# A change to a kernel

A Trainium2 kernel in raw Bass. Each change is traced through the code before it is run; then its result is given, and at the end why.

## The inputs

From the reference program:

~~~python
kernel_name = 'mk_gnn_preln_d2_gnn_r8_095f28'
~~~

The reference program's inputs, by name, type and shape:

~~~text
x: float32 [6250, 512]
src: int32 [100000]
dst: int32 [100000]
L0_gnn_W_l: float32 [512, 512]
L0_gnn_b_l: float32 [512]
L0_gnn_W_r: float32 [512, 512]
L0_gnn_gamma: float32 [512]
L0_gnn_beta: float32 [512]
L1_gnn_virt_h: float32 [1, 512]
L1_gnn_virt_edge_index: int32 [2, 1]
L1_gnn_Wq: float32 [512, 512]
L1_gnn_Wk: float32 [512, 512]
L1_gnn_Wv: float32 [512, 512]
L1_gnn_bn_gamma: float32 [512]
L1_gnn_bn_beta: float32 [512]
~~~

## The kernel

This version passes the check below. Parts that the changes do not touch are left out, as marked.

~~~python
from contextlib import ExitStack
import concourse.bass as bass
from concourse import mybir
F32 = mybir.dt.float32
F32R = mybir.dt.float32r
I32 = mybir.dt.int32
I16 = mybir.dt.int16
ALU = mybir.AluOpType
ACT = mybir.ActivationFunctionType
AX = mybir.AxisListType.X
ds = bass.ds
P = 128
EPS = 1e-5
HEADS = 8
def build(nc, x, src, dst, W_l, b_l, W_r, gamma0, beta0, Wq, Wk, Wv, gamma1, beta1, out):
    N, D = x.shape
    E = src.shape[0]
    DH = D // HEADS
    KC = D // P
    WINDOWS = -(-N // P)
    LAST = N - (WINDOWS - 1) * P
    WIDTH = D + HEADS
    G = 2
    GE = G * P
    GROUPS = -(-E // GE)
    U = 8
    H = U // 2
    ITERS = -(-(GROUPS + WINDOWS - 1) // U)
    STEPS = ITERS * U
    TCH = -(-(STEPS + U) // P)
    TS = TCH * P
# ... lines 32 to 37 left out
    assert WINDOWS * WIDTH < 1 << 15 and N <= OUTSIDE and WINDOWS == 2 * PAIRS + 1 == NB * FOURS + 1 and TS <= 512 and GROUPS <= 512 and D == 512
# ... lines 39 to 46 left out
    def sb(ctx, name, shape, dt=F32):
        return ctx.enter_context(nc.sbuf_tensor(name, shape, dt))
    def pb(ctx, name, shape):
        return ctx.enter_context(nc.psum_tensor(name, shape, F32))
    life = ExitStack()
    def sem(name):
        return life.enter_context(nc.semaphore(name))
    def sems(name, n):
        return [sem(f"{name}{k}") for k in range(n)]
    with life:
        sums = sb(life, "sums", [P, WINDOWS * WIDTH])
# ... lines 58 to 62 left out
        par_t = sb(life, "par_t", [1, TS], I16)
        new_t = sb(life, "new_t", [1, TS], I16)
        zero = sb(life, "zero", [1, D], F32R)
        ident = sb(life, "ident", [P, P])
        ones = sb(life, "ones", [P, P])
        lane = sb(life, "lane", [P, P])
        alone_count = sem("alone_count")
        def alone(eng):
            eng.sem_inc(alone_count, 1)
        def window(w, width=D):
            return sums[:, ds(w * WIDTH, width)]
# ... lines 74 to 78 left out
        def prepare():
            with ExitStack() as ctx:
# ... lines 81 to 85 left out
                before = sb(ctx, "before", [P, GROUPS])
# ... lines 87 to 101 left out
                ps_f = pb(ctx, "ps_f", [P, 512])
                ps_b = pb(ctx, "ps_b", [P, 512])
                ps_c = pb(ctx, "ps_c", [P, 512])
                ps_t = [pb(ctx, f"ps_t{k}", [P, 512]) for k in range(2)]
                filled, padded, got_first = sem("filled"), sem("padded"), sem("got_first")
                made, const = sem("made"), sem("const")
                first_f, first_b, counted = sem("first_f"), sem("first_b"), sem("counted")
                summed_b, table_row, cols_ps, cols_sb = sem("summed_b"), sem("table_row"), sem("cols_ps"), sem("cols_sb")
                rows_got, masked, turned, stored = sem("rows_got"), sem("masked"), sem("turned"), sem("stored")
                chain = sem("chain")
                @nc_block()
                def _(block):
# ... lines 114 to 127 left out
                    def _(pool):
# ... lines 129 to 131 left out
                        nc.gpsimd.memset(ones[:, :], 1.0).then_inc(const, 1)
# ... lines 133 to 148 left out
                    def _(pe):
                        pe.wait_ge(const, 6)
                        pe.wait_ge(first_f, 1)
                        nc.tensor.matmul(ps_f[:, 0:GROUPS], ones[0:1, :], first[0:1, :], start=True, stop=True).then_inc(first_b, 1)
                        pe.wait_ge(counted, 1)
                        nc.tensor.matmul(ps_b[:, 0:TS], ones[0:WINDOWS - 1, :], passed[0:WINDOWS - 1, :],
                                         start=True, stop=True).then_inc(summed_b, 1)
                        pe.wait_ge(table_row, 1)
                        for k, row in enumerate((grp_c, win)):
                            for c in range(TCH):
                                last = nc.tensor.matmul(ps_c[:, 2 * (k * TCH + c):2 * (k * TCH + c) + 1],
                                                        row[0:1, c * P:(c + 1) * P], ones[0:1, 0:1], start=True, stop=True)
                        last.then_inc(cols_ps, 1)
                        for n, (table, c) in enumerate((t, c) for t in range(2) for c in range(TCH)):
# ... lines 163 to 167 left out
                            for g in range(G):
                                last = nc.tensor.transpose(ps_t[n % 2][:, g * P:(g + 1) * P],
                                                           given[:, g * P:(g + 1) * P], ident[:, :])
                            last.then_inc(turned, 1)
                    @block.vector
                    def _(dve):
                        done = [0]
                        def then(ins):
                            done[0] += 1
                            ins.then_inc(chain, 1)
                            dve.wait_ge(chain, done[0])
                        dve.wait_ge(const, 6)
                        dve.wait_ge(got_first, 16)
                        nc.vector.tensor_copy(first[:, :], first_i[:, :]).then_inc(first_f, 1)
                        dve.wait_ge(first_b, 1)
                        then(nc.vector.tensor_scalar(before[:, :], ps_f[:, 0:GROUPS], bound[:, 0:1], None, ALU.is_lt))
                        then(nc.vector.tensor_reduce(cnt[:, :], before[:, :], AX, ALU.add))
                        then(nc.vector.tensor_tensor(pos[:, :], cnt[:, :], part[:, :], ALU.add))
                        nc.vector.tensor_scalar(passed[:, :], step[:, :], pos[:, 0:1], None, ALU.is_ge).then_inc(counted, 1)
                        dve.wait_ge(summed_b, 1)
                        then(nc.vector.tensor_tensor(grp[:, :], step[0:1, :], ps_b[0:1, 0:TS], ALU.subtract))
                        then(nc.vector.tensor_scalar(neg[:, :], grp[:, :], 0.0, None, ALU.is_lt))
                        then(nc.vector.tensor_tensor(win[:, :], ps_b[0:1, 0:TS], neg[:, :], ALU.subtract))
                        then(nc.vector.tensor_scalar(col_t[:, :], win[:, :], float(WIDTH), None, ALU.mult))
                        nc.vector.tensor_scalar(grp_c[:, :], grp[:, :], 0.0, float(GROUPS), ALU.max, ALU.min).then_inc(table_row, 1)
# ... lines 193 to 199 stand in the diff
                        then(nc.vector.memset(new_t[:, 0:1], 1))
                        then(nc.vector.tensor_tensor(new_t[:, 1:TS], win[:, 1:TS], win[:, 0:TS - 1], ALU.not_equal))
                        dve.wait_ge(cols_ps, 1)
                        then(nc.vector.tensor_copy(grp_col[:, :], ps_c[:, 0:2 * TCH:2]))
                        then(nc.vector.tensor_scalar(win_col[:, :], ps_c[:, 2 * TCH:4 * TCH:2], float(P), None, ALU.mult))
                        dve.sem_inc(cols_sb, 1)
                        dve.wait_ge(rows_got, 16 * 2 * TCH)
                        for c in range(TCH):
                            then(nc.vector.tensor_scalar(rel[:, c, :], eidx[:, 1, c, :], win_col[:, c:c + 1], None, ALU.subtract))
                            then(nc.vector.tensor_scalar(inw[:, c, :], rel[:, c, :], 0.0, None, ALU.is_ge))
                            then(nc.vector.scalar_tensor_tensor(off[:, c, :], rel[:, c, :], float(P), inw[:, c, :],
                                                                ALU.is_lt, ALU.mult))
                            then(nc.vector.tensor_scalar(inw[:, c, :], off[:, c, :], -float(OUTSIDE), float(OUTSIDE),
                                                         ALU.mult, ALU.add))
                            nc.vector.tensor_tensor(idf[:, c, :], eidx[:, 0, c, :], inw[:, c, :], ALU.add).then_inc(masked, 1)
                        for n, (table, c) in enumerate((t, c) for t in range(2) for c in range(TCH)):
# ... lines 216 to 219 left out
        def dense(layer, given, A_bc=None, C_bc=None):
            M = len(given)
            tag = str(layer)
            with ExitStack() as ctx:
# ... lines 224 to 242 left out
                ps_t = [pb(ctx, f"ps_t{tag}{k}", [P, 512]) for k in range(2)]
                ps_o = [[pb(ctx, f"ps_o{tag}{k}{j}", [P, 512]) for j in range(M)] for k in range(2)]
                w_in, w_turned, w_high, w_split, b_in = (sem(n + tag) for n in ("w_in", "w_turned", "w_high", "w_split", "b_in"))
                x_in, t_made, t_sum, normal = sems("x_in" + tag, 2), sem("t_made" + tag), sem("t_sum" + tag), sem("normal" + tag)
                var_ready, dev_ready, shift_ready, h_made = (sem(n + tag) for n in ("var_ready", "dev_ready", "shift_ready", "h_made"))
                q_high = sem("q_high" + tag)
                turned, high, split, made, by_act, by_dve = (
                    sem(n + tag) for n in ("turned", "high", "split", "made", "by_act", "by_dve"))
# ... lines 251 to 254 left out
                def _(block):
                    @block.sync
                    def _(sp):
                        def load(w, par, n=P):
                            if later(w):
                                sp.wait_ge(t_made if layer else h_made, w - 1)
                            sp.dma_start(x_sb[0:n, par, :], x[ds(w * P, n), :]).then_inc(x_in[par], 16)
                        def keep(w, par):
                            sp.wait_ge(h_made, w + 1)
                            sp.dma_start(x1_d[ds(w * P, P), :], x1[:, par, :]).then_inc(kept[par], 16)
                            sp.dma_start(h1_d[ds(w * P, P), :], h[:, par, :]).then_inc(kept[par], 16)
                        def store(w, par):
                            sp.wait_ge(by_act, w + 1)
                            sp.wait_ge(by_dve, w + 1)
                            rows = ds(w * P, P)
                            if layer:
                                sp.dma_start(q_d[rows, :], q_sb[:, par, :, :].rearrange("p a d -> p (a d)").bitcast(F32)).then_inc(stored[par], 16)
                                sp.dma_start(kv_d[rows, :], o_sb[:, par, :, :].rearrange("p a d -> p (a d)")).then_inc(stored[par], 16)
                            else:
                                sp.dma_start(y_d[rows, :], o_sb[:, par, 0, :]).then_inc(stored[par], 16)
                                sp.dma_start(z_d[rows, :], o_sb[:, par, 1, :]).then_inc(stored[par], 16)
# ... lines 276 to 315 left out
                    def _(dve):
# ... lines 317 to 328 left out
                        def statistics(w, i, par):
                            at = w * 6
                            def then(ins, k):
                                ins.then_inc(normal, 1)
                                dve.wait_ge(normal, at + k)
                            if layer:
                                if later(w):
                                    dve.wait_ge(kept[par], 32 * i)
                                then(nc.vector.tensor_tensor(x1[:, par, :], window(w), A_bc[:, :], ALU.mult), 1)
                                dve.wait_ge(t_sum, w + 1)
                                then(nc.vector.tensor_tensor(x1[:, par, :], x1[:, par, :], x_sb[:, par, :], ALU.add), 2)
                                dve.sem_inc(t_made, 1)
                            else:
                                dve.wait_ge(x_in[par], 16 * (i + 1))
                                dve.sem_inc(normal, 2)
                            then(nc.vector.bn_stats(st[:, :], x1[:, par, :]), 3)
                            alone(dve)
                            then(nc.vector.bn_aggr(mv[:, :], st[:, :]), 4)
# ... lines 347 to 350 left out
                            then(nc.vector.reciprocal(rs[:, par:par + 1], sd[:, :]), 5)
                            then(nc.vector.scalar_tensor_tensor(nb[:, par:par + 1], mv[:, 0:1], -1.0, rs[:, par:par + 1],
                                                                ALU.mult, ALU.mult), 6)
                            dve.sem_inc(shift_ready, 1)
# ... lines 355 to 358 left out
                        def read(w, i, par):
# ... lines 360 to 362 left out
                            if layer:
                                nc.vector.tensor_copy(o_sb[:, par, 0, :], ps_o[par][1][:, :])
                                dve.wait_ge(q_high, w + 1)
                                nc.vector.scalar_tensor_tensor(q_sb[:, par, 1, :], ps_o[par][0][:, :], DH ** -0.5,
                                                               q_sb[:, par, 0, :].bitcast(F32), ALU.mult, ALU.subtract).then_inc(by_dve, 1)
# ... lines 368 to 440 left out
                    def _(pe):
                        if not layer:
                            for k in range(M):
                                pe.wait_ge(w_in, 16 * (k + 1))
                                for c in range(KC):
# ... lines 446 to 448 left out
                                    for o in range(KC):
                                        last = nc.tensor.transpose(ps_o[n % 2][0][:, o * P:(o + 1) * P],
                                                                   w_st[:, o, c * P:(c + 1) * P], ident[:, :])
                                    last.then_inc(w_turned, 1)
                            pe.wait_ge(b_in, 16)
                            nc.tensor.matmul(ps_o[0][1][:, :], ones[0:1, :], b_row[0:1, :], start=True, stop=True).then_inc(w_turned, 1)
                        def turn(w, par):
# ... lines 456 to 458 left out
                            for c in range(KC):
                                last = nc.tensor.transpose(ps_t[par][:, c * P:(c + 1) * P], h[:, par, c * P:(c + 1) * P], ident[:, :])
                            last.then_inc(turned, 1)
                        def products(w, par):
# ... lines 463 to 466 left out
                            for k in range(M):
                                for c in range(KC):
                                    hi, lo = (t[:, par, c * P:(c + 1) * P] for t in (hT_hi, hT_lo))
                                    for j, (a, b) in enumerate(((hi, w_hi), (hi, w_lo), (lo, w_hi))):
                                        last = nc.tensor.matmul(ps_o[par][k][:, :], a, b[:, k, c, :],
                                                                start=(c == 0 and j == 0), stop=(c == KC - 1 and j == 2))
                                last.then_inc(made, 1)
                        turn(0, 0)
                        pe.wait_ge(w_split, M * KC + (0 if layer else 1))
                        for w in range(2):
                            turn(w + 1, 1 - w)
                            products(w, w)
                        with pe.Fori(1, PAIRS) as i:
                            for par in range(2):
                                turn(2 * i + par + 1, 1 - par)
                                products(2 * i + par, par)
                        products(WINDOWS - 1, 0)
        def aggregate():
            with ExitStack() as ctx:
# ... lines 486 to 494 stand in the diff
                    def _(act):
                        def stage(i, half):
                            nc.scalar.copy(idx[:, half, :], src_t[:, ds((i * U + half * H) * G, H * G)]).then_inc(staged, 1)
                        for half in range(2):
                            stage(0, half)
                        with act.Fori(0, ITERS) as i:
                            for half in range(2):
                                for u in range(half * H, half * H + H):
                                    act.wait_ge(rows_in[u], (i + 1) * 16 * G)
                                alone(act)
                                stage(i + 1, half)
                    @block.gpsimd
                    def _(pool):
                        limit = pool.alloc_register("limit0")
                        pool.reg_mov(limit, N - 1)
                        pool.wait_ge(cleared, 1)
                        with pool.Fori(0, ITERS) as i:
                            for u in range(U):
                                if u % H == 0:
                                    pool.wait_ge(staged, i * 2 + u // H + 1)
                                pool.wait_ge(ps_made, i * U + u + 1)
                                alone(pool)
                                for g in range(G):
                                    k = (u % H) * G + g
                                    pool.indirect_dma_start(rows[:, u, g, :], None, y_d[0:N, :],
                                                            bass.IndirectOffsetOnAxis(idx[:, u // H, k:k + 1], 0),
                                                            bounds_check=limit, oob_is_err=False).then_inc(rows_in[u], 16)
                    @block.vector
                    def _(dve):
                        nc.vector.memset(rows[:, :, :, :], 0.0).then_inc(cleared, 1)
                        def one_hot(i, u):
                            s = i * U + u
                            dve.wait_ge(ps_made, s + U - 3)
                            nc.vector.tensor_tensor(hot[:, u % 4, :, :], lane[:, :].unsqueeze(1).to_broadcast([P, G, P]),
# ... lines 529 to 540 stand in the diff
                            new = load_values(mybir.EngineType.DVE, new_t, i * U - 1, U, 1)
# ... lines 542 to 566 stand in the diff
            _, values = nc.values_load_multi_w_load_instructions(
                table[0:1, ds(s, n)], engines=[engine], min_val=0, max_val=most,
                skip_runtime_bounds_check_because="a step's window is one of 0..WINDOWS-1 by how the tables are made")
            return values
        def open_window(pe, pss, par, new, s, flushed):
# ... lines 572 to 592 stand in the diff
                rd = sb(ctx, "rd", [P, WINDOWS])
                sq = sb(ctx, "sq", [P, NB, D])
                z_in, degrees, added_z, rect, squared, zero1, zero2, summed1, summed2 = (
                    sems("z_in", NB), sem("degrees"), sem("added_z"), sem("rect"), sem("squared"), sem("zero1"), sem("zero2"),
                    sem("summed1"), sem("summed2"))
                @nc_block()
                def _(block):
                    @block.sync
                    def _(sp):
                        def load(w, par):
                            sp.wait_ge(added_z, w + 1)
                            sp.dma_start(z[:, par, :], z_d[ds(w * P, P), :]).then_inc(z_in[par], 16)
                        with sp.Fori(0, FOURS) as i:
                            for par in range(NB):
                                load(NB * i + par, par)
                        load(WINDOWS - 1, 0)
                    @block.vector
                    def _(dve):
                        nc.vector.memset(S1[:, :], 0.0).then_inc(zero1, 1)
                        degree = sums[:, :].rearrange("p (w c) -> p w c", c=WIDTH)[:, :, D]
# ... lines 613 to 617 left out
                        spread = sums[:, :].rearrange("p (w c) -> p w c", c=WIDTH)[:, :, D + 1]
                        nc.vector.tensor_copy(spread, rd[:, :]).then_inc(degrees, 1)
                        dve.wait_ge(degrees, 3)
                        dve.sem_inc(added_z, NB)
                        def add_z(w, i, par):
                            dve.wait_ge(z_in[par], 16 * (i + 1))
                            alone(dve)
                            nc.vector.scalar_tensor_tensor(window(w), window(w), sums[:, ds(w * WIDTH + D + 1, 1)], z[:, par, :],
                                                           ALU.mult, ALU.add).then_inc(added_z, 1)
                        def add_h(w, n=P):
                            dve.wait_ge(rect, w + 1)
                            nc.vector.tensor_tensor(S1[0:n, :], S1[0:n, :], window(w)[0:n, :], ALU.add).then_inc(summed1, 1)
# ... lines 630 to 642 left out
                    def _(act):
                        def rectify(w):
                            act.wait_ge(added_z, w + NB + 1)
                            alone(act)
                            nc.scalar.activation(window(w), window(w), ACT.Relu).then_inc(rect, 1)
                        def square(w, i, par):
# ... lines 649 to 652 left out
                            nc.scalar.activation(sq[:, par, :], window(w), ACT.Square).then_inc(squared, 1)
# ... lines 654 to 684 left out
        def coefficients(tag, gamma, beta, S1, S2, A_bc, C_bc):
            with ExitStack() as ctx:
# ... lines 687 to 689 left out
                ps_s = [pb(ctx, f"ps_s{tag}{k}", [P, 512]) for k in range(4)]
                gb_in, tot, chain, var_ready, dev_ready = (sem(n + tag) for n in ("gb_in", "tot", "cchain", "bn_var", "bn_dev"))
                @nc_block()
                def _(block):
# ... lines 694 to 698 left out
                    def _(pe):
                        nc.tensor.matmul(ps_s[0][:, :], ones[:, :], S1[:, :], start=True, stop=True).then_inc(tot, 1)
                        nc.tensor.matmul(ps_s[1][:, :], ones[:, :], S2[:, :], start=True, stop=True).then_inc(tot, 1)
                        pe.wait_ge(gb_in, 32)
                        for k in range(2):
                            nc.tensor.matmul(ps_s[2 + k][:, :], ones[0:1, :], gb[0:1, k, :], start=True, stop=True).then_inc(tot, 1)
                    @block.vector
                    def _(dve):
                        done = [0]
                        def then(ins):
                            done[0] += 1
                            ins.then_inc(chain, 1)
                            dve.wait_ge(chain, done[0])
                        dve.wait_ge(tot, 1)
                        then(nc.vector.tensor_scalar(mu[:, :], ps_s[0][:, :], 1.0 / N, None, ALU.mult))
                        then(nc.vector.tensor_tensor(var[:, :], mu[:, :], mu[:, :], ALU.mult))
                        dve.wait_ge(tot, 2)
                        then(nc.vector.scalar_tensor_tensor(var[:, :], ps_s[1][:, :], 1.0 / N, var[:, :], ALU.mult, ALU.subtract))
                        nc.vector.tensor_scalar(var[:, :], var[:, :], 0.0, EPS, ALU.max, ALU.add).then_inc(var_ready, 1)
                        dve.wait_ge(dev_ready, 1)
                        then(nc.vector.reciprocal(var[:, :], var[:, :]))
                        dve.wait_ge(tot, 4)
                        then(nc.vector.tensor_tensor(A_bc[:, :], ps_s[2][:, :], var[:, :], ALU.mult))
                        then(nc.vector.tensor_tensor(mu[:, :], mu[:, :], A_bc[:, :], ALU.mult))
                        then(nc.vector.tensor_tensor(C_bc[:, :], ps_s[3][:, :], mu[:, :], ALU.subtract))
                    @block.scalar
                    def _(act):
                        act.wait_ge(var_ready, 1)
                        nc.scalar.activation(var[:, :], var[:, :], ACT.Sqrt).then_inc(dev_ready, 1)
        def attend():
            def by_scalar(u):
                return 5 + u % 2
            with ExitStack() as ctx:
                kv = sb(ctx, "kv", [P, U, G, 2 * D])
                q = sb(ctx, "q", [P, QB * 2 * D], F32R)
                hot = sb(ctx, "hot1", [P, U, G, P])
                hotT = sb(ctx, "hotT", [P, 2, G * P], F32R)
# ... lines 736 to 751 stand in the diff
                        return None
                    return s, i + (u + delta) // U, (u + delta) % U
                @nc_block()
                def _(block):
                    def times(eng, at, first, last, held):
                        for t in range(first, 0):
                            at(-1, t + U, held(t, t + 1))
                        regs = held(0, U)
                        for u in range(U):
                            at(0, u, regs)
                        with eng.Fori(1, ITERS - 1) as i:
                            regs = held(i * U, None)
                            for u in range(U):
                                at(i, u, regs)
                        regs = held(STEPS - U, STEPS)
                        for u in range(U):
                            at(ITERS - 1, u, regs)
                        for t in range(STEPS, STEPS + last):
                            at(ITERS, t - STEPS, held(t, t + 1))
                    def no_registers(t0, t1):
                        return None
                    def registers(engine, table, lead, most):
                        def held(t0, t1):
                            if t1 is None:
                                vals = load_values(engine, table, t0 + lead, U, most)
                                return lambda u: vals[u]
                            a, b = max(t0 + lead, 0), min(t1 + lead, STEPS)
                            if a >= b:
                                return None
                            vals = load_values(engine, table, a, b - a, most)
                            return lambda u: vals[u - (a - lead) % U]
                        return held
                    @block.sync
                    def _(sp):
                        def fetch(i, u, regs):
                            s, r = i * U + u, u % QB
                            row, col, new = regs
                            sp.wait_ge(expanded, s + 1)
                            sp.dma_start(q[:, ds(col[u], 2 * D)].bitcast(F32), q_d[ds(row[u], P), :], cond=new[u]).then_inc(q_in[r], 16)
                        with sp.Fori(0, ITERS) as i:
                            regs = [load_values(mybir.EngineType.SP, table, i * U, U, most) for table, most in
                                    ((row_t, (WINDOWS - 1) * P), (qcol_t, (QB - 1) * 2 * D), (new_t, 1))]
# ... lines 794 to 796 left out
                    def _(pool):
# ... lines 798 to 800 left out
                        with pool.Fori(0, ITERS) as i:
                            for u in range(U):
                                if u % H == 0:
                                    pool.wait_ge(staged, i * 2 + u // H + 1)
                                pool.wait_ge(ps_made, i * U + u + 1)
                                alone(pool)
                                k = (u % H) * G
                                nc.gpsimd.tensor_scalar(hot[:, u, 0, :], lane[:, :], rel[:, u // H, k:k + 1], None,
                                                        ALU.is_equal).then_inc(hot_made, 1)
# ... lines 810 to 815 left out
                    def _(act):
                        act.sem_inc(copied, 1)
                        def stage(i, half):
                            at = ds((i * U + half * H) * G, H * G)
                            nc.scalar.copy(rel[:, half, :], rel_t[:, at])
                            nc.scalar.copy(idx[:, half, :], src_t[:, at]).then_inc(staged, 1)
                        def copy_hot(s, i, u):
                            act.wait_ge(turned, s + 1)
                            act.wait_ge(expanded, s + 3)
                            nc.scalar.copy(hotT[:, u % 2, :], ps_h[:, 0:G * P]).then_inc(copied, 1)
                        def weigh(s, i, u):
                            act.wait_ge(clipped, s + 1)
                            nc.scalar.activation(wgt[:, u, :], score[:, u, :], ACT.Exp).then_inc(weighed, 1)
                            act.wait_ge(weighed, s + 1)
                            for g in range(G):
                                for h in range(by_scalar(u)):
                                    v = kv[:, u, g, D + h * DH:D + (h + 1) * DH]
                                    last = nc.scalar.mul(v, v, wgt[:, u, g * HEADS + h:g * HEADS + h + 1])
                            last.then_inc(by_act, 1)
                        def restage(i, half):
                            for u in range(half * H, half * H + H):
                                act.wait_ge(rows_in[u], 16 * G * (i + 1))
                            act.wait_ge(hot_made, (i * 2 + half + 1) * H)
                            act.wait_ge(hot_made_1, (i * 2 + half + 1) * H)
                            alone(act)
                            stage(i + 1, half)
                        def at(i, u, regs):
                            if step := steps(i, u, -1):
                                weigh(*step)
                            if u == H and (not isinstance(i, int) or 0 <= i < ITERS):
                                restage(i, 0)
                            if u == 0 and (not isinstance(i, int) or 0 < i < ITERS):
                                restage(i - 1, 1)
                            if step := steps(i, u, 2):
                                copy_hot(*step)
                        for half in range(2):
                            stage(0, half)
                        times(act, at, -2, 1, no_registers)
# ... lines 854 to 860 stand in the diff
                            nc.vector.tensor_scalar(hot[:, u, 1, :], lane[:, :], rel[:, u // H, (u % H) * G + 1:(u % H) * G + 2],
                                                    None, ALU.is_equal).then_inc(hot_made_1, 1)
                        def multiply(s, i, u):
# ... lines 864 to 870 stand in the diff
                            v = kv[:, u, :, D + HA * DH:2 * D].rearrange("p g (h d) -> p g h d", d=DH)
# ... lines 872 to 878 stand in the diff
                        def clip(s, i, u):
                            dve.wait_ge(reduced, s + 1)
                            nc.vector.tensor_scalar(score[:, u, :], score[:, u, :], -5.0, 5.0, ALU.max, ALU.min).then_inc(clipped, 1)
# ... lines 882 to 889 stand in the diff
                            if step := steps(i, u, -1):
                                scale(*step)
                            if step := steps(i, u, 0):
                                reduce(*step)
                            if step := steps(i, u, -1):
                                flush(*step, new(u))
                            if step := steps(i, u, 3):
                                one_hot(*step)
                            if step := steps(i, u, 0):
# ... lines 899 to 905 stand in the diff
                        pe.sem_inc(flushed, 1)
                        pe.sem_inc(expanded, QB)
                        def turn(s, i, u):
                            pe.wait_ge(hot_made, s + 1)
                            pe.wait_ge(hot_made_1, s + 1)
                            pe.wait_ge(copied, s + 1)
                            for g in range(G):
                                last = nc.tensor.transpose(ps_h[:, g * P:(g + 1) * P], hot[:, u, g, :], ident[:, :])
                            last.then_inc(turned, 1)
                        def expand(s, i, u, col):
                            pe.wait_ge(copied, s + 2)
                            pe.wait_ge(q_in[u % QB], 16 * (i * (U // QB) + u // QB + 1))
# ... lines 918 to 924 stand in the diff
                            open_window(pe, pss, par, new, s, flushed)
                            pe.wait_ge(by_act, s + 1)
                            pe.wait_ge(by_dve, s + 1)
# ... lines 928 to 936 stand in the diff
                            col, par, new = held
                            if step := steps(i, u, -2):
                                total(*step, par(u), new(u))
                            if step := steps(i, u, 2):
                                turn(*step)
# ... lines 942 to 948 stand in the diff
            with ExitStack() as ctx:
                h1 = sb(ctx, "h1b", [P, NB, D])
                sq = sb(ctx, "sq1", [P, NB, D])
                ps_1 = pb(ctx, "ps_1", [P, 512])
                zero2, h_in, inverse, weighted, made, squared, summed1, summed2 = (
                    sem("zeroed_S2"), sems("h_in2", NB), sem("inverse"), sem("weighted"), sem("h_made2"), sem("squared1"),
                    sem("summed1b"), sem("summed2b"))
                @nc_block()
                def _(block):
                    @block.sync
                    def _(sp):
                        def load(w, b):
                            sp.wait_ge(made, w + 1)
                            sp.dma_start(h1[:, b, :], h1_d[ds(w * P, P), :]).then_inc(h_in[b], 16)
                        with sp.Fori(0, FOURS) as i:
# ... lines 964 to 979 left out
                    def _(pe):
                        def total(w, n=P):
                            pe.wait_ge(made, w + NB + 1)
                            nc.tensor.matmul(ps_1[:, :], ones[0:n, :], window(w)[0:n, :], start=isinstance(w, int) and w == 0,
# ... lines 984 to 991 left out
                    def _(act):
                        def square(w, b):
# ... lines 994 to 997 left out
                            nc.scalar.activation(sq[:, b, :], window(w), ACT.Square).then_inc(squared, 1)
# ... lines 999 to 1005 left out
                    def _(dve):
                        dve.sem_inc(made, NB)
                        weights = sums[:, :].rearrange("p (w c) -> p w c", c=WIDTH)[:, :, D:WIDTH]
# ... lines 1009 to 1012 left out
                        def weight(w):
                            v = window(w).rearrange("p (h d) -> p h d", h=HEADS)
                            z = sums[:, ds(w * WIDTH + D, HEADS)].unsqueeze(2).to_broadcast([P, HEADS, DH])
                            nc.vector.tensor_tensor(v, v, z, ALU.mult).then_inc(weighted, 1)
                        def add_h1(w, i, b):
                            dve.wait_ge(h_in[b], 16 * (i + 1))
                            dve.wait_ge(weighted, w + 1)
                            nc.vector.tensor_tensor(window(w), window(w), h1[:, b, :], ALU.add).then_inc(made, 1)
# ... lines 1021 to 1027 left out
                        nc.vector.tensor_scalar(S1[:, :], ps_1[:, :], 1.0 / P, None, ALU.mult)
        def finish(A_bc, C_bc):
            with ExitStack() as ctx:
                x1 = sb(ctx, "x1b", [P, NB, D])
                o = sb(ctx, "o", [P, NB, D])
                x_in, shifted, scaled, done, stored = sems("x_in3", NB), sem("shifted"), sem("scaled1"), sem("done"), sems("stored_", NB)
                @nc_block()
                def _(block):
                    @block.sync
                    def _(sp):
                        def load(w, b):
                            sp.wait_ge(done, w + 1)
                            sp.dma_start(x1[:, b, :], x1_d[ds(w * P, P), :]).then_inc(x_in[b], 16)
# ... lines 1041 to 1045 left out
                    def _(act):
                        def store(w, b, n=P):
                            act.wait_ge(done, w + NB + 1)
                            act.dma_start(out[ds(w * P, n), :], o[0:n, b, :]).then_inc(stored[b], 16)
# ... lines 1050 to 1065 left out
                    def _(dve):
                        dve.sem_inc(done, NB)
                        def scale(w):
                            nc.vector.tensor_tensor(window(w), window(w), A_bc[:, :], ALU.mult).then_inc(scaled, 1)
                        def add(w, i, b):
# ... lines 1071 to 1074 left out
                            nc.vector.tensor_tensor(o[:, b, :], window(w), x1[:, b, :], ALU.add).then_inc(done, 1)
# ... lines 1076 to 1107 left out
~~~

## The check

Each version is built for the chip and then run in the instruction-level simulator with its race detector on. The run must end, and the outputs must be finite and agree with the reference within bounds. A version can fail by a data race, a semaphore race, a deadlock, NaN or inf, wrong values, a read of memory that it has not written, or a refusal by the build. The simulator fills memory that was never written with NaN and refuses most reads of bytes that still belong to an earlier tile. The race detector takes semaphore waits and drains, with what follows from them, as order. Queue order serves between TensorE's matmuls and transposes, except in the row-tile case below; on another engine it does not order a compute instruction's write after an earlier compute instruction's read, whatever the distance. It also counts as data races, when nothing orders them, two engines on one PSUM bank and 32-partition quadrant, reads included; two matmuls from different row tiles of one tiling mode into one bank and quadrant; and two Pool instructions in which different Q7 cores both read or both write the same 16 partitions, the cores being counted from each operand's start partition. A wait on an engine's compute instruction covers its earlier compute instructions. Most reads of SBUF or PSUM bytes last written under another tensor's name are refused, padding included.

## Change 1, to the kernel above

~~~diff
--- before.py
+++ after.py
@@ -193,7 +193,7 @@
                         then(nc.vector.tensor_scalar(row_t[:, :], win[:, :], float(P), None, ALU.mult))
                         then(nc.vector.tensor_copy(qcol_t[:, :], win[:, :]))
                         then(nc.vector.tensor_scalar(par_t[:, :], qcol_t[:, :], 1, None, ALU.bitwise_and))
-                        then(nc.vector.tensor_scalar(par_t[:, :], par_t[:, :], 1024.0, None, ALU.mult))
+                        then(nc.vector.tensor_scalar(par_t[:, :], par_t[:, :], float(D), None, ALU.mult))
                         then(nc.vector.memset(zero[:, :].bitcast(F32), 0.0))
                         then(nc.vector.tensor_scalar(qcol_t[:, :], qcol_t[:, :], QB - 1, None, ALU.bitwise_and))
                         then(nc.vector.tensor_scalar(qcol_t[:, :], qcol_t[:, :], float(2 * D), None, ALU.mult))
@@ -486,9 +486,10 @@
                 rows = sb(ctx, "rows", [P, U, G, D])
                 hot = sb(ctx, "hot", [P, 4, G, P])
                 idx = sb(ctx, "idx", [P, 2, H * G], I32)
-                pss = pb(ctx, "pss", [P, 2048])
+                pss = pb(ctx, "pss", [P, 2 * D])
+                psc = pb(ctx, "psc", [P, 512])
                 cleared, staged, rows_in = sem("cleared"), sem("staged"), sems("rows_in", U)
-                hot_made, ps_made, flushed = sem("hot_made"), sem("ps_made"), sem("flushed")
+                hot_made, ps_made, flushed, counted = sem("hot_made"), sem("ps_made"), sem("flushed"), sem("counts_flushed")
                 @nc_block()
                 def _(block):
                     @block.scalar
@@ -529,12 +530,13 @@
                                                     rel_t[:, ds(s * G, G)].unsqueeze(2).to_broadcast([P, G, P]),
                                                     ALU.is_equal).then_inc(hot_made, 1)
                         def flush(s, new):
-                            flush_before(dve, pss, D + 1, s, new, ps_made, U, flushed)
+                            flush_before(dve, pss, psc, 1, s, new, ps_made, U, flushed, counted)
                         new = load_values(mybir.EngineType.DVE, new_t, 0, U, 1)
                         for u in range(U):
                             one_hot(0, u)
                             if u == 1:
                                 dve.sem_inc(flushed, 1)
+                                dve.sem_inc(counted, 1)
                             elif u:
                                 flush(u - 1, new[u - 1])
                         with dve.Fori(1, ITERS) as i:
@@ -542,25 +544,28 @@
                             for u in range(U):
                                 one_hot(i, u)
                                 flush(i * U + u - 1, new[u])
+                        [new] = load_values(mybir.EngineType.DVE, new_t, STEPS - 1, 1, 1)
+                        flush(STEPS - 1, new)
                         dve.wait_ge(ps_made, U + STEPS)
-                        flush_last(pss, D + 1, flushed)
+                        flush_last(pss, psc, 1, flushed)
                     @block.tensor
                     def _(pe):
                         pe.sem_inc(ps_made, U)
                         pe.sem_inc(flushed, 1)
                         with pe.Fori(0, ITERS) as i:
-                            par = load_values(mybir.EngineType.PE, par_t, i * U, U, 1024)
+                            par = load_values(mybir.EngineType.PE, par_t, i * U, U, D)
                             new = load_values(mybir.EngineType.PE, new_t, i * U, U, 1)
                             for u in range(U):
                                 s = i * U + u
                                 pe.wait_ge(hot_made, s + 1)
                                 open_window(pe, pss, par[u], new[u], s, flushed)
-                                for g in range(G):
-                                    last = nc.tensor.matmul(pss[:, ds(par[u] + D, 2)], hot[:, u % 4, g, :], ones[:, 0:2],
-                                                            start=False, stop=(g == G - 1), skip_group_check=True)
                                 pe.wait_ge(rows_in[u], (i + 1) * 16 * G)
                                 for g in range(G):
-                                    last = nc.tensor.matmul(pss[:, ds(par[u], D)], hot[:, u % 4, g, :], rows[:, u, g, :],
+                                    nc.tensor.matmul(pss[:, ds(par[u], D)], hot[:, u % 4, g, :], rows[:, u, g, :],
+                                                     start=False, stop=(g == G - 1), skip_group_check=True)
+                                open_counts(pe, psc, new[u], s, counted)
+                                for g in range(G):
+                                    last = nc.tensor.matmul(psc[:, 0:2], hot[:, u % 4, g, :], ones[:, 0:2],
                                                             start=False, stop=(g == G - 1), skip_group_check=True)
                                 last.then_inc(ps_made, 1)
         def load_values(engine, table, s, n, most):
@@ -572,21 +577,28 @@
             pe.wait_ge(flushed, s + 1)
             with pe.If(new):
                 nc.tensor.matmul(pss[:, ds(par, D)], zero[0:1, 0:P], zero[0:1, :], start=True, stop=False, skip_group_check=True)
-                nc.tensor.matmul(pss[:, ds(par + D, HEADS)], zero[0:1, 0:P], zero[0:1, 0:HEADS], start=True, stop=False, skip_group_check=True)
-        def flush_before(dve, pss, width, s, new, ps_made, lead, flushed):
+        def open_counts(pe, psc, new, s, counted):
+            pe.wait_ge(counted, s + 1)
+            with pe.If(new):
+                nc.tensor.matmul(psc[:, 0:HEADS], zero[0:1, 0:P], zero[0:1, 0:HEADS], start=True, stop=False, skip_group_check=True)
+        def flush_before(dve, pss, psc, width, s, new, ps_made, lead, flushed, counted):
             with dve.If(new):
                 [col] = load_values(mybir.EngineType.DVE, col_t, s - 1, 1, (WINDOWS - 1) * WIDTH)
-                [par] = load_values(mybir.EngineType.DVE, par_t, s - 1, 1, 1024)
+                [par] = load_values(mybir.EngineType.DVE, par_t, s - 1, 1, D)
                 dve.wait_ge(ps_made, s + lead)
                 alone(dve)
-                nc.vector.tensor_copy(sums[:, ds(col, width)], pss[:, ds(par, width)]).then_inc(flushed, 1)
+                nc.vector.tensor_copy(sums[:, ds(col + D, width)], psc[:, 0:width]).then_inc(counted, 1)
+                nc.vector.tensor_copy(sums[:, ds(col, D)], pss[:, ds(par, D)]).then_inc(flushed, 1)
+                dve.wait_ge(counted, s + 1)
                 dve.wait_ge(flushed, s + 2)
                 alone(dve)
             with dve.Else():
+                dve.sem_inc(counted, 1)
                 dve.sem_inc(flushed, 1)
-        def flush_last(pss, width, flushed):
-            par = (WINDOWS - 1) % 2 * 1024
-            nc.vector.tensor_copy(window(WINDOWS - 1, width), pss[:, par:par + width]).then_inc(flushed, 1)
+        def flush_last(pss, psc, width, flushed):
+            par = (WINDOWS - 1) % 2 * D
+            nc.vector.tensor_copy(window(WINDOWS - 1), pss[:, par:par + D])
+            nc.vector.tensor_copy(sums[:, ds((WINDOWS - 1) * WIDTH + D, width)], psc[:, 0:width]).then_inc(flushed, 1)
         def combine(S1, S2):
             with ExitStack() as ctx:
                 z = sb(ctx, "z_sb", [P, NB, D])
@@ -736,16 +748,17 @@
                 score = sb(ctx, "score", [P, U, G * HEADS])
                 wgt = sb(ctx, "wgt", [P, U, G * HEADS])
                 idx = sb(ctx, "idx1", [P, 2, H * G], I32)
-                ps_q = pb(ctx, "ps_q", [P, G * D])
+                ps_q = [pb(ctx, f"ps_q{k}", [P, G * D]) for k in range(2)]
                 rel = sb(ctx, "rel1", [P, 2, H * G])
                 ps_h = pb(ctx, "ps_h", [P, 512])
-                pss = pb(ctx, "psa", [P, 2048])
+                pss = pb(ctx, "psa", [P, 2 * D])
+                psc = pb(ctx, "psw", [P, 512])
                 cleared, staged, rows_in, q_in = sem("cleared1"), sem("staged1"), sems("rows_in1_", U), sems("q_in", QB)
                 hot_made, hot_made_1, turned, copied, expanded, multiplied = (
                     sem("hot_made1"), sem("hot_made1_1"), sem("hot_turned"), sem("hot_copied"), sem("expanded"), sem("multiplied"))
                 reduced, clipped, weighed, by_act, by_dve = (
                     sem("reduced"), sem("clipped"), sem("weighed"), sem("scaled_by_act"), sem("scaled_by_dve"))
-                ps_made, flushed = sem("ps_made1"), sem("flushed1")
+                ps_made, flushed, counted = sem("ps_made1"), sem("flushed1"), sem("weights_flushed")
                 def steps(i, u, delta):
                     s = i * U + u + delta
                     if isinstance(i, int) and not 0 <= s < STEPS:
@@ -854,7 +867,7 @@
                     @block.vector
                     def _(dve):
                         nc.vector.memset(kv[:, :, :, :], 0.0).then_inc(cleared, 1)
-                        dve.sem_inc(multiplied, 1)
+                        dve.sem_inc(multiplied, 2)
                         def one_hot(s, i, u):
                             dve.wait_ge(ps_made, s + 1)
                             dve.wait_ge(staged, (s // H if isinstance(s, int) else i * 2 + u // H) + 1)
@@ -864,7 +877,7 @@
                             dve.wait_ge(rows_in[u], 16 * G * (i + 1))
                             dve.wait_ge(expanded, QB + s + 1)
                             k = kv[:, u, :, 0:D]
-                            nc.vector.tensor_tensor(k, k, ps_q[:, :].rearrange("p (g d) -> p g d", g=G), ALU.mult).then_inc(multiplied, 1)
+                            nc.vector.tensor_tensor(k, k, ps_q[u % 2][:, :].rearrange("p (g d) -> p g d", g=G), ALU.mult).then_inc(multiplied, 1)
                         def scale(s, i, u):
                             dve.wait_ge(weighed, s + 1)
                             HA = by_scalar(u)
@@ -872,7 +885,7 @@
                             w = wgt[:, u, :].rearrange("p (g h) -> p g h", g=G)[:, :, HA:HEADS]
                             nc.vector.tensor_tensor(v, v, w.unsqueeze(3).to_broadcast([P, G, HEADS - HA, DH]), ALU.mult).then_inc(by_dve, 1)
                         def reduce(s, i, u):
-                            dve.wait_ge(multiplied, s + 2)
+                            dve.wait_ge(multiplied, s + 3)
                             nc.vector.tensor_reduce(score[:, u, :].rearrange("p (g h) -> p g h", g=G),
                                                     kv[:, u, :, 0:D].rearrange("p g (h d) -> p g h d", h=HEADS),
                                                     AX, ALU.add).then_inc(reduced, 1)
@@ -882,8 +895,9 @@
                         def flush(s, i, u, new):
                             if isinstance(s, int) and s == 0:
                                 dve.sem_inc(flushed, 1)
+                                dve.sem_inc(counted, 1)
                             else:
-                                flush_before(dve, pss, WIDTH, s, new, ps_made, U, flushed)
+                                flush_before(dve, pss, psc, HEADS, s, new, ps_made, U, flushed, counted)
                         def at(i, u, new):
                             if step := steps(i, u, 0):
                                 multiply(*step)
@@ -899,7 +913,7 @@
                                 clip(*step)
                         times(dve, at, -3, 1, registers(mybir.EngineType.DVE, new_t, -1, 1))
                         dve.wait_ge(ps_made, U + STEPS)
-                        flush_last(pss, WIDTH, flushed)
+                        flush_last(pss, psc, HEADS, flushed)
                     @block.tensor
                     def _(pe):
                         pe.sem_inc(ps_made, U)
@@ -918,7 +932,7 @@
                             pe.wait_ge(multiplied, s + 1)
                             for g in range(G):
                                 for k in range(2):
-                                    last = nc.tensor.matmul(ps_q[:, g * D:(g + 1) * D], hotT[:, u % 2, g * P:(g + 1) * P],
+                                    last = nc.tensor.matmul(ps_q[u % 2][:, g * D:(g + 1) * D], hotT[:, u % 2, g * P:(g + 1) * P],
                                                             q[:, ds(col + k * D, D)], start=(k == 0), stop=(k == 1))
                             last.then_inc(expanded, 1)
                         def total(s, i, u, par, new):
@@ -928,9 +942,10 @@
                             for g in range(G):
                                 nc.tensor.matmul(pss[:, ds(par, D)], hot[:, u, g, :], kv[:, u, g, D:2 * D],
                                                  start=False, stop=(g == G - 1), skip_group_check=True)
+                            open_counts(pe, psc, new, s, counted)
                             pe.wait_ge(weighed, s + 1)
                             for g in range(G):
-                                last = nc.tensor.matmul(pss[:, ds(par + D, HEADS)], hot[:, u, g, :], wgt[:, u, g * HEADS:(g + 1) * HEADS],
+                                last = nc.tensor.matmul(psc[:, 0:HEADS], hot[:, u, g, :], wgt[:, u, g * HEADS:(g + 1) * HEADS],
                                                         start=False, stop=(g == G - 1), skip_group_check=True)
                             last.then_inc(ps_made, 1)
                         def at(i, u, held):
@@ -942,7 +957,7 @@
                             if step := steps(i, u, 1):
                                 expand(*step, col(u))
                         ahead = registers(mybir.EngineType.PE, qcol_t, 1, (QB - 1) * 2 * D)
-                        parity = registers(mybir.EngineType.PE, par_t, -2, 1024)
+                        parity = registers(mybir.EngineType.PE, par_t, -2, D)
                         starts = registers(mybir.EngineType.PE, new_t, -2, 1)
                         times(pe, at, -2, 2, lambda t0, t1: (ahead(t0, t1), parity(t0, t1), starts(t0, t1)))
         def attended(S1, S2):
~~~

### Trace

1. Hunks in order.
- `par_t` is scaled by `float(D)` = 512 instead of 1024.
- aggregate: `pss` becomes [P, 1024], a new `psc` [P, 512] holds the counts, and there is a new semaphore `counted` ("counts_flushed").
- aggregate DVE: `counted` is raised at u == 1, a flush of step STEPS-1 is added after the loop, and `flush_last` takes `psc`.
- aggregate PE: row matmuls come first, then `open_counts`, then count matmuls into `psc[:, 0:2]`.
- helpers: `open_counts` is new, `flush_before` makes two copies, and `flush_last` makes two copies.
- attend: `ps_q` becomes two tensors, `pss` shrinks, `psw` and "weights_flushed" are new, `multiplied` starts at 2, and `reduce` waits for s+3.
- attend PE: `expand` writes `ps_q[u % 2]`, `total` puts the weights in `psc`, and the parity limit is D.

2. PSUM space and banks. A bank is 512 fp32. In aggregate, `pss` takes 2 banks and `psc` 1. In attend, `ps_q` takes 2 x 2 = 4, `ps_h` 1, `pss` 2 and `psw` 1, which totals 8. The Trainium skill's PSUM page gives 8 banks per partition, so it fits exactly. The parity is 0 or 512, so each `ds(par, D)` fills one whole bank. `WINDOWS == 2 * PAIRS + 1` is odd, so `flush_last` reads par 0, which matches the table.

3. Value ranges. `par_t` is int16 and holds 0 or 512. `ds(par, D)` ends at 1024 at most, inside `pss`. The copy to `sums[:, ds(col + D, width)]` ends at column D+8 = 520 = WIDTH in attend and D+1 in aggregate, the same columns as before. Column D+1 is still written by combine itself.

4. Can PE overwrite counts in the single `psc` before the flush has read them? Only DVE raises `counted`: once for step 0, then once per flush. After flush(s) it is s+1. PE at step s does `pe.wait_ge(counted, s + 1)` outside the `If`, so every step waits for flush(s). With new[s] = 1, flush(s) first waits `ps_made >= s + U`, which with the initial 8 means steps 0..s-1 are complete, and the copy of `psc` itself raises `counted`. With s = 1: ps_made must be 9, so step 0 is done; the copy gives counted 2; PE step 1 waits for 2. The read and the next write are ordered both ways, bank conflict included.

5. The same for `pss`. `flushed` is 1 (PE) + 1 (DVE) + s after flush(s), hence s+2. PE step s waits for s+1, which is flush(s-1). While flush(s) reads the bank of window(s-1), PE step s writes the other bank because new[s] = 1. PE step s+1, which could open the old bank again, waits for s+2, raised by the `pss` copy. The banks stay apart.

6. Can an `Else` increment overtake a copy's increment? An `If` ends with `dve.wait_ge(counted, s + 1)` and `dve.wait_ge(flushed, s + 2)`, both equal to the values after its own copies. Each sequencer increment that follows comes after both copies, so neither count can be reached by a different increment. The step-0 increments have no earlier `counted` increment to race with.

7. Aggregate progress. PE step 0 needs counted 1. DVE gives it at u = 1, after `one_hot(0, 1)` with ps_made >= 6, and the initial value is 8. PE step s needs flush(s), which stands after one_hot(s+1). That waits for ps_made >= s+6, so steps up to s-3 are done. Flush(s) then needs step s-1 at most. No cycle forms. At a loop seam, step 8 needs flush(8); iteration i = 1 loads `new_t` from 7, so u = 1 gives s = 8 with new[1] = new_t[8].

8. Last trip. The loop ends with flush(STEPS-2), giving counted STEPS-1. PE's step STEPS-1 waits for STEPS. Would it hang? The added `[new] = load_values(..., STEPS - 1, 1, 1)` and `flush(STEPS - 1, new)` raise it to STEPS, and its possible wait is only for step STEPS-2. DVE then waits `U + STEPS` before `flush_last`. The hang is closed by that added flush.

9. Accumulation bits. `open_counts` writes `psc[:, 0:HEADS]` with start=True, clearing that bank's bits and writing zeros. Count matmuls use start=False on columns 0:2 or 0:8, all inside the eight. The `pss` opener covers all 512 columns of its bank. new_t[0] is set to 1, so both are opened before the first accumulation, and DVE reads only written columns. Moving the openers apart does not mix groups, because each bank has one group. TensorE completes matmuls in program order, so `ps_made` on the last count matmul covers the row matmuls and the last read of `hot`.

10. `ps_q` double buffer. U = 8, so u % 2 equals s % 2 for the shifted steps as well. expand(s) waits for multiplied >= s+1. The start is 2 and multiply(k) brings it to k+3, so multiply(s-2) has finished, and it was the last reader of this half. expand(0) needs 1 and expand(1) needs 2, both met at the start. multiply(s) waits `expanded >= QB + s + 1`, its own expand. reduce(s) waits for s+3, exactly multiply(s). PE writing the other half uses other banks.

11. expand can now run one step further ahead. Is `hotT` still safe? copy_hot(s) waits for expanded >= s+3 with QB initial credits, a condition tied to PE's reads and not to `multiplied`. expand(s) waits copied >= s+2, with copied starting at 1, so copy_hot(s) is done. `ps_h` is guarded by `copied` too. `q` is refilled on `expanded`. None of these relied on the old `multiplied` wait. The line defining QB is left out.

12. Attend progress. PE slot t runs total(t-2), turn(t+2), expand(t+1). total(s) in slot s+2 now needs flush(s), in DVE slot s+1. That slot first needs expand(s+1), from PE slot s, and weighed(s), from ACT slot s+1; flush(s) then needs total(s-1), from PE slot s+1. All are earlier. one_hot(s+4), after the flush, feeds turn(s+4), which is after total(s). The tail t = STEPS on DVE runs scale(STEPS-1) and flush(STEPS-1), loading new_t[STEPS-1] at index 0. total(STEPS-1) gets counted = STEPS.

13. `flush_last`: its first copy carries no increment, but the copies write disjoint columns, and the second one's completion covers the first. Both read after every matmul is complete. The new operands are fp32 PSUM reads into SBUF on VectorE, which is legal. There are two more semaphores, and the new names collide with no printed name.

14. Weighing: no fault appears. The riskiest new access is DVE's read of the single `psc` bank against PE's next counts. It is closed by `pe.wait_ge(counted, s + 1)` outside the `If`, together with the added flush of STEPS-1 in aggregate. The forecast is that the version passes.

Verdict before the run: it passes the check (chance of passing: 90 in 100).

### Result

The version passed the check.

## Why change 1 passed

A near version deadlocked:

~~~text
DeadlockException: Deadlock detected!
simulate(): machine quiescent with 7 timeline(s) still parked — deadlock:
  The program has branches, so an instruction said to be still to come may never run.
  Core 0: PE is stuck at I-1985 (CompareAndBranch, just before kernel.py:581): counts_flushed (Sem156) is 439 and must be >= 440. DVE I-1065 (TensorCopy, kernel.py:588) would have added 1, but DVE has gone past it and it hasn't run.
[cut]
~~~

From that version to this one:

~~~diff
--- before.py
+++ after.py
@@ -545,4 +545,6 @@
                                 one_hot(i, u)
                                 flush(i * U + u - 1, new[u])
+                        [new] = load_values(mybir.EngineType.DVE, new_t, STEPS - 1, 1, 1)
+                        flush(STEPS - 1, new)
                         dve.wait_ge(ps_made, U + STEPS)
                         flush_last(pss, psc, 1, flushed)
~~~

In this version each step on TensorE needs its own flush, because `open_counts` runs `pe.wait_ge(counted, s + 1)` outside its `If`. The single `psc` bank cannot be reopened until VectorE has read it. The row sums alternate between two banks, so their wait, `flushed` at s + 1, is already met by flush(s - 1).

The aggregate loop flushes `i * U + u - 1`, so it ends at STEPS - 2 and leaves `counted` at STEPS - 1. The added `flush(STEPS - 1, new)` raises it to STEPS before `dve.wait_ge(ps_made, U + STEPS)`. That flush itself waits at most for step STEPS - 2, so it closes no cycle.

The near version lacks those two lines. Its message has `counts_flushed` at 439 where 440 is needed, so s = 439 = STEPS - 1 and STEPS is 440. TensorE waits for the missing increment, and by the code VectorE can go no further than its `ps_made` wait. The copy that the message names has been passed. In attend, the tail of `times` already runs flush(STEPS - 1).

The deciding rule, that the last wait must be matched by an increment placed before the final join, comes from the code, and the message confirms it.

The trace in hindsight. The forecast was right. Step 8 decided it: it asked whether the last count wait could be met, found STEPS - 1 after the loop, and named the added flush; the near run's 439 against 440 is exactly that gap. Steps 4 and 5 hold on recount: `counted` is s + 1 and `flushed` s + 2 after flush(s). Step 10's s + 3 and step 2's eight banks also hold. Step 11 rested on QB, whose value is left out: `copy_hot(s)` waiting for `expanded` at s + 3 covers expand(s - 2) only if QB is at most 4. The pass settles that doubt and the ordering doubts of steps 6 and 12 for the simulator only; no chip run is shown.

To carry over. When a double-buffered PSUM result moves to a single bank, its consumer's flush must run one step closer to the producer. Recount the last trip, and check that the flush for which the producer's last step waits is issued before the consumer waits for all of the producer's work.
